# A change to a kernel

A Trainium2 kernel in Tile for eight cores. Each change is traced through the code before it is run; then its result is given, and at the end why.

## The inputs

From the reference program:

~~~python
kernel_name = 'mk_seq_preln_d2_jaxref_r8_714adf'
~~~

The reference program's inputs, by name, type and shape, before any split over the cores:

~~~text
L0_attn_x: bfloat16 [8, 512, 128]
L0_attn_w_in: bfloat16 [128, 128]
L0_attn_log_lambda: bfloat16 [128]
L0_attn_w_out: bfloat16 [128, 128]
L0_attn_D_skip: bfloat16 [128]
L0_attn_ln1_g: bfloat16 [128]
L0_attn_ln1_b: bfloat16 [128]
L0_attn_ln2_g: bfloat16 [128]
L0_attn_ln2_b: bfloat16 [128]
L0_attn_w1: bfloat16 [256, 128]
L0_attn_b1: bfloat16 [256]
L0_attn_w2: bfloat16 [128, 256]
L0_attn_b2: bfloat16 [128]
L0_ffn_router_w: bfloat16 [8, 128]
L0_ffn_w1: bfloat16 [8, 256, 128]
L0_ffn_w2: bfloat16 [8, 128, 256]
L1_attn_Wq: bfloat16 [128, 128]
L1_attn_Wk: bfloat16 [128, 128]
L1_attn_Wv: bfloat16 [128, 128]
L1_attn_Wo: bfloat16 [128, 128]
L1_ffn_gate_w: bfloat16 [128, 8]
L1_ffn_bias: bfloat16 [8]
L1_ffn_up_w: bfloat16 [8, 128, 512]
L1_ffn_up_b: bfloat16 [8, 512]
L1_ffn_down_w: bfloat16 [8, 512, 128]
L1_ffn_down_b: bfloat16 [8, 128]
L1_ffn_sw_up: bfloat16 [128, 512]
L1_ffn_sb_up: bfloat16 [512]
L1_ffn_sw_down: bfloat16 [512, 128]
L1_ffn_sb_down: bfloat16 [128]
~~~

## The kernel

This version passes the check below. Parts that the changes do not touch are left out, as marked.

~~~python
import concourse.bass as bass
from concourse import mybir
from concourse.replica_groups import get_cc_xor_peer_info
F32 = mybir.dt.float32
BF = mybir.dt.bfloat16
AF = mybir.ActivationFunctionType
OP = mybir.AluOpType
AX = mybir.AxisListType
PSUM = bass.MemoryType.PSUM
EPS = 1e-5
LNEXP = "natural_log_exp_and_others"
GELU = "gelu_and_others"
def input_shard_spec():
    return {"L0_attn_x": (("core_a", "core_b", "hbm"), None, None)}
def kernel(tc, ins, outs):
    body(tc, ins, outs)
def body(tc, ins, outs):
    nc = tc.nc
    out = outs[0]
    ENG = mybir.EngineType
    md = tc.manual_schedule(engines={ENG.Activation, ENG.SP, ENG.PE, ENG.DVE})
    md.__enter__()
    mc = tc.manual_schedule(engines={ENG.Pool})
    mc.__enter__()
    T = 512
    NT = 4
    with (
        tc.tile_pool(name="const", bufs=1) as cp,
        tc.tile_pool(name="act", bufs=1) as ap,
        tc.tile_pool(name="work", bufs=2) as wp,
    ):
        x_nat = cp.tile([128, NT, 128], BF, name="x_nat")
        wa = cp.tile([128, 6, 128], BF, name="wa")
        fw1T = cp.tile([128, 1, 2048], BF, name="fw1T")
        fw2T = cp.tile([128, 2, 1024], BF, name="fw2T")
        upw = cp.tile([128, 9, 512], BF, name="upw")
        dww = cp.tile([128, 9, 4, 128], BF, name="dww")
# ... lines 38 to 42 left out
        wq4 = cp.tile([128, 4, 128], BF, name="wq4")
# ... lines 44 to 48 left out
        ubc = cp.tile([128, 9, 512], BF, name="ubc")
        nc.sync.dma_start(ubc[:, 8, :], ins["L1_ffn_sw_up"][:][0:1, :].to_broadcast([128, 512]))
        nc.sync.dma_start(ubc[:, 0:8, :], ins["L1_ffn_up_w"][:][:, 0:1, :].rearrange("e h i -> h e i").to_broadcast([128, 8, 512]))
        nc.sync.dma_start(dww[:, 8, :, :], ins["L1_ffn_sw_down"][:].rearrange("(c p) h -> p c h", p=128))
        nc.sync.dma_start(upw[:, 0:8, :], ins["L1_ffn_up_w"][:].rearrange("e h i -> h e i"))
        nc.sync.dma_start(dww[:, 0:8, :, :].rearrange("p e c h -> p (e c) h"), ins["L1_ffn_down_w"][:].rearrange("e (c p) h -> p (e c) h", p=128))
        vca = cp.tile([128, 4], BF, name="vca")
        vcb = cp.tile([128, 4], BF, name="vcb")
        def col(eng, tl, i, nme, w=1):
            eng.dma_start(tl[:, i:i + w], ins[nme][:].rearrange("(w d) -> d w", w=w), allow_slow_non_contiguous=True)
        col(nc.scalar, vca, 0, "L0_attn_ln1_g")
        col(nc.scalar, vca, 1, "L0_attn_ln1_b")
        nc.scalar.preload_act_table_set(LNEXP)
        eps1 = cp.tile([128, 1], F32, name="eps1")
        nc.vector.memset(eps1[:], EPS)
        eps2 = cp.tile([128, 1], F32, name="eps2")
        nc.vector.memset(eps2[:], EPS * EPS / (1 + EPS))
        wz = cp.tile([128, 128], BF, name="wz")
        nc.vector.memset(wz[:], 0.0)
        ident = cp.tile([128, 128], BF, name="ident")
        nc.gpsimd.memset(ident[:], 0.0)
        nc.gpsimd.affine_select(ident[:], ident[:], [[-1, 128]], OP.not_equal, 1.0, base=0, channel_multiplier=1)
        col(nc.gpsimd, vca, 2, "L0_attn_log_lambda")
        col(nc.gpsimd, vca, 3, "L0_attn_D_skip")
        col(nc.gpsimd, vcb, 0, "L0_attn_ln2_g")
        col(nc.gpsimd, vcb, 1, "L0_attn_ln2_b")
        lmn = cp.tile([128, 2], F32, name="lmn")
        nc.gpsimd.tensor_scalar(lmn[:, 0:1], vca[:, 2:3], 0.0, None, OP.min)
        nc.gpsimd.tensor_scalar(lmn[:, 1:2], vca[:, 2:3], -1.0, 0.0, OP.mult, OP.min)
        col(nc.gpsimd, vcb, 2, "L0_attn_b1", 2)
        b2r = cp.tile([1, 128], BF, name="b2r")
        nc.gpsimd.dma_start(b2r[:], ins["L0_attn_b2"][:].rearrange("(o d) -> o d", o=1))
        ones = cp.tile([1, 128], BF, name="ones")
        nc.vector.memset(ones[:], 1.0)
        vrow = cp.tile([8, 128], BF, name="vrow")
        nc.gpsimd.dma_start(vrow[:], ins["L0_ffn_router_w"][:])
        gw = cp.tile([128, 8], BF, name="gw")
        nc.gpsimd.dma_start(gw[:], ins["L1_ffn_gate_w"][:])
        gwb = cp.tile([128, 8], BF, name="gwb")
        nc.gpsimd.dma_start(gwb[:], ins["L1_ffn_gate_w"][:][0:1, :].to_broadcast([128, 8]))
        gbias = cp.tile([1, 8], BF, name="gbias")
        nc.gpsimd.dma_start(gbias[:], ins["L1_ffn_bias"][:].rearrange("(o d) -> o d", o=1))
        dbias = cp.tile([9, 128], BF, name="dbias")
        nc.gpsimd.dma_start(dbias[0:8, :], ins["L1_ffn_down_b"][:])
        nc.gpsimd.dma_start(dbias[8:9, :], ins["L1_ffn_sb_down"][:].rearrange("(o d) -> o d", o=1))
        cmask = cp.tile([128, 128], BF, name="cmask")
        nc.gpsimd.memset(cmask[:], 0.0)
        nc.gpsimd.affine_select(cmask[:], cmask[:], [[-1, 128]], OP.is_ge, -1e30, base=0, channel_multiplier=1)
        VA = ap.tile([128, NT, 16, 9], BF, name="VA")
        nc.gpsimd.memset(VA[:], 1.0)
        gm = cp.tile([128, 4], BF, name="gm")
# ... lines 100 to 102 left out
        nhalf = cp.tile([128, 1], F32, name="nhalf")
        nc.gpsimd.memset(nhalf[:], -0.5)
        vc = cp.tile([128, 8], F32, name="vc")
        g1, b1l, lgl, Dsk, g2 = (vc[:, i:i + 1] for i in range(5))
        def stats(srcs, nme):
            n = len(srcs)
            st = wp.tile([128, n, 6], F32, name="st_" + nme)
            mv = wp.tile([128, n, 2], F32, name="mv_" + nme)
            for i, s in enumerate(srcs):
                nc.vector.bn_stats(st[:, i, :], s)
                nc.vector.bn_aggr(mv[:, i, :], st[:, i, :])
            return mv
        def rstd(mv, n, nme, eps=None):
            r = wp.tile([128, n], F32, name="r_" + nme)
            nc.scalar.activation(r[:], mv[:, :, 1], AF.Ln, bias=(eps or eps1)[:])
            nc.scalar.activation(r[:], r[:], AF.Exp, scale=-0.5)
            return r
        def norm(dst, src, mv, r, i, eng=None):
            (eng or nc.vector).tensor_scalar(dst, src, mv[:, i, 0:1], r[:, i:i + 1], OP.subtract, OP.mult)
        rwT = cp.tile([128, 8], BF, name="rwT")
        wqT = cp.tile([128, 4, 128], BF, name="wqT")
        wkm = cp.tile([128, 4, 128], BF, name="wkm")
        nc.gpsimd.memset(wkm[:], 0.0)
        z1T = ap.tile([128, T], BF, name="z1T")
        acc = ap.tile([128, NT, 128], F32, name="acc")
        waT = cp.tile([128, 6, 128], BF, name="waT")
        with tc.tile_pool(name="psA", bufs=1, space=PSUM) as pa:
            def pt(shape=None, dt=F32):
                return pa.tile(shape or [128, 512], dt, name="pa", tag="pa", bufs=4)
            wt2 = pa.tile([128, 1024], BF, name="wt2")
            wmt = pa.tile([128, 512], F32, name="wm")
            def fl(n):
                for _ in range(n):
                    nc.tensor.matmul(wmt[:, 0:128], wz[:], wz[:], start=True, stop=True, skip_group_check=True)
            H = (0, 1)
            zr = ap.tile([128, NT, 128], BF, name="zr")
            z0 = ap.tile([128, NT, 128], BF, name="z0")
            st0 = wp.tile([128, NT, 6], F32, name="st0")
            mv0 = wp.tile([128, NT, 2], F32, name="mv0")
            r2 = wp.tile([128, NT], F32, name="r2")
            r1 = wp.tile([128, NT], F32, name="r1")
            g1p = cp.tile([128, 1], F32, name="g1p")
            dgD = cp.tile([128, 128], BF, name="dgD")
            nmr = cp.tile([128, NT], F32, name="nmr")
            lsum = cp.tile([128, 1], F32, name="lsum")
            lam2 = cp.tile([128, 2], F32, name="lam2")
            woT = cp.tile([128, 128], BF, name="woT")
            w1g = cp.tile([128, 2, 128], BF, name="w1g")
            b1p = cp.tile([128, 2], F32, name="b1p")
# ... lines 152 to 155 left out
            for h in H:
                for t in (2 * h, 2 * h + 1):
                    nc.vector.bn_stats(st0[:, t, :], x_nat[:, t, :])
                for t in (2 * h, 2 * h + 1):
                    nc.vector.bn_aggr(mv0[:, t, :], st0[:, t, :])
                hs = slice(2 * h, 2 * h + 2)
                nc.scalar.activation(r2[:, hs], mv0[:, hs, 1], AF.Ln, bias=eps2[:])
                if h == 0:
# ... lines 164 to 167 left out
            nc.vector.tensor_copy(vc[:, 0:4], vca[:])
            nc.vector.tensor_scalar(g1p[:], vca[:, 0:1], float((1 + EPS) ** -0.5), None, OP.mult)
            nc.vector.tensor_add(lsum[:], lmn[:, 0:1], lmn[:, 1:2])
            zps = []
# ... lines 172 to 175 left out
            for h in H:
                zp = pt([128, 1024], BF)
                for i in range(2):
# ... lines 179 to 182 left out
                    if t == 1:
                        nc.vector.tensor_scalar(lam2[:], lmn[:], lsum[:], None, OP.mult)
                    nc.tensor.transpose(zp[:, i * 128:(i + 1) * 128], zr[:, t, :], ident[:])
                    fl(1)
                zps.append(zp)
            nc.vector.tensor_copy(waT[:, 0, :], wt1[:, 0:128])
            nc.vector.scalar_tensor_tensor(nmr[:], mv0[:, :, 0], -1.0, r1[:], OP.mult, OP.mult)
            nc.vector.tensor_scalar(woT[:], wt1[:, 128:256], lam2[:, 1:2], None, OP.mult)
            nc.vector.tensor_scalar(dgD[:], ident[:], Dsk, None, OP.mult)
            us = []
            for h in H:
                u = ap.tile([128, 256], BF, name="u%d" % h)
                nc.scalar.activation(u[:], zps[h][:, 0:256], AF.Identity, bias=b1l, scale=g1p[:])
                us.append(u)
            hps = [pa.tile([128, 4, 128], F32, name="hp", tag="hp", bufs=2) for _ in H]
            ys = []
            prev = 0.0
            for h in H:
                up = pt()
                nc.tensor.matmul(up[:, 0:256], waT[:, 0, :], us[h][:], start=True, stop=True)
                y = ap.tile([128, 256], BF, name="ys%d" % h)
                nc.vector.tensor_tensor_scan(y[:], lam2[:, 0:1].to_broadcast([128, 256]), up[:, 0:256], prev, OP.mult, OP.add)
                prev = y[:, 255:256]
                ys.append(y)
                if h == 0:
                    fl(2)
# ... lines 209 to 216 left out
            mvh = [wp.tile([128, 2, 2], F32, name="mvh%d" % h) for h in H]
            sth = [wp.tile([128, 2, 6], F32, name="sth%d" % h) for h in H]
            rh = [wp.tile([128, 2], F32, name="rh%d" % h) for h in H]
            for h in H:
                hp = hps[h]
                for i in range(2):
                    sl = slice(i * 128, (i + 1) * 128)
                    nc.tensor.matmul(hp[:, i, :], us[h][:, sl], dgD[:], start=i == 0, stop=False, skip_group_check=True)
                nc.tensor.matmul(hp[:, 0:2, :], ident[:], z0[:, 2 * h:2 * h + 2, :], start=False, stop=False, skip_group_check=True)
                if h == 0:
                    fl(2)
                for i in range(2):
                    sl = slice(i * 128, (i + 1) * 128)
                    nc.tensor.matmul(hp[:, i, :], ys[h][:, sl], woT[:], start=False, stop=True, skip_group_check=True)
                for i in range(2):
                    nc.vector.bn_stats(sth[h][:, i, :], hp[:, i, :])
# ... lines 233 to 251 left out
            for h in H:
                h2 = ap.tile([128, 2, 128], BF, name="h2%d" % h)
# ... lines 254 to 260 left out
                h2T = ap.tile([128, 256], BF, name="h2T%d" % h)
# ... lines 262 to 264 left out
            for h in H:
                hid = [ap.tile([128, 256], BF, name="hid%d%d" % (h, c)) for c in range(2)]
# ... lines 267 to 276 left out
            for h in H:
# ... lines 278 to 280 left out
                stz = wp.tile([128, 2, 6], F32, name="stz%d" % h)
                mv = wp.tile([128, 2, 2], F32, name="mvz%d" % h)
# ... lines 283 to 291 left out
            for h in H:
                z1 = ap.tile([128, 2, 128], BF, name="z1%d" % h)
# ... lines 294 to 305 left out
        def stats_mv(h, nme):
            return (wp.tile([128, 2, 6], F32, name="st_%s%d" % (nme, h)), wp.tile([128, 2, 2], F32, name="mv_%s%d" % (nme, h)))
        with tc.tile_pool(name="psB", bufs=1, space=PSUM, reuse_waits="tile") as pb:
            def p2():
                return pb.tile([128, 2, 512], F32, name="p2", tag="p2", bufs=3)
            def p1(dt=F32):
                return pb.tile([128, 512] if dt == F32 else [128, 1024], dt, name="p1", tag="p1", bufs=2)
            hps, yps = [], {}
            def b_up(e):
                hp = p2()
                for h in range(2) if e == 0 else ():
                    for c in range(2):
                        nc.tensor.matmul(hp[:, c, h * 256:(h + 1) * 256], fw1T[:, 0, c * 128:(c + 1) * 128], z1T[:, h * 256:(h + 1) * 256],
                                         start=True, stop=True)
                for c in range(2) if e else ():
                    nc.tensor.matmul(hp[:, c, :], fw1T[:, 0, e * 256 + c * 128:e * 256 + (c + 1) * 128], z1T[:], start=True, stop=True)
                hps.append(hp)
            def b_down(e):
                ha = wp.tile([128, 2, T], BF, name="ha", bufs=3)
                nc.scalar.activation(ha[:], hps[e][:], AF.Gelu)
                yp = p1()
                for t in range(NT):
                    for c in range(2):
                        nc.tensor.matmul(yp[:, t * 128:(t + 1) * 128], ha[:, c, t * 128:(t + 1) * 128],
                                         fw2T[:, c, e * 128:(e + 1) * 128], start=c == 0, stop=c == 1)
                yps[e] = yp
            def b_add(e, ts):
                for t in ts:
                    nc.vector.scalar_tensor_tensor(acc[:, t, :], yps[e][:, t * 128:(t + 1) * 128], gate[:, t, e:e + 1], acc[:, t, :], OP.mult, OP.add)
# ... lines 335 to 338 left out
            lg = ap.tile([128, NT, 8], F32, name="lg")
            nc.vector.tensor_copy(lg[:].rearrange("p a b -> p (a b)"), lgp[:, 0:32])
            b_up(1)
            mx = ap.tile([128, NT, 8], F32, name="mx")
            for t in range(NT):
                nc.vector.max(mx[:, t, :], lg[:, t, :])
            m12 = ap.tile([128, NT], F32, name="m12")
            nc.vector.tensor_add(m12[:], mx[:, :, 0], mx[:, :, 1])
            mk = ap.tile([128, NT, 8], F32, name="mk")
            nc.vector.tensor_tensor(mk[:], lg[:], mx[:, :, 1:2].to_broadcast([128, NT, 8]), OP.is_ge)
            dl = ap.tile([128, NT, 8], F32, name="dl")
            nc.vector.scalar_tensor_tensor(dl[:], m12[:].unsqueeze(2).to_broadcast([128, NT, 8]), -0.5, lg[:], OP.mult, OP.add)
            tg = ap.tile([128, NT, 8], F32, name="tg")
            gate = ap.tile([128, NT, 8], F32, name="gate")
# ... lines 353 to 363 left out
            def statc(h):
                st, mv = stats_mv(h, "c")
                for i in range(2):
                    nc.vector.bn_stats(st[:, i, :], acc[:, 2 * h + i, :])
                for i in range(2):
                    nc.vector.bn_aggr(mv[:, i, :], st[:, i, :])
                mvs.append(mv)
# ... lines 371 to 378 left out
            z2n = [ap.tile([128, 128], BF, name="z2n%d" % t) for t in range(NT)]
# ... lines 380 to 383 left out
        x3 = ap.tile([128, NT, 128], F32, name="x3")
        z3h = [ap.tile([128, 256], BF, name="z3h%d" % h) for h in range(2)]
        evd = [nc.dram_tensor("evd%d" % h, [7, 2, 128, 128], BF) for h in range(2)]
        zts = [ap.tile([128, 128], BF, name="zts%d" % t) for t in range(NT)]
        for t in range(NT):
            nc.gpsimd.memset(zts[t][:, 0:1], 1.0)
        gwd = cp.tile([128, 8], F32, name="gwd")
        gwh = cp.tile([128, 8], BF, name="gwh")
        gwl = cp.tile([128, 8], BF, name="gwl")
# ... lines 393 to 401 left out
        with tc.tile_pool(name="psM", bufs=1, space=PSUM, reuse_waits="tile") as pmm:
            def pm(dt=F32):
                return pmm.tile([128, 512] if dt == F32 else [128, 1024], dt, name="pm", tag="pm", bufs=1)
            def po():
                return pmm.tile([128, 512], F32, name="po", tag="po", bufs=1)
            psS = tc.tile_pool(name="psS", bufs=1, space=PSUM, reuse_waits="tile")
            pc = psS.__enter__()
            def psu():
                return pc.tile([128, 2, 512], F32, name="psu", tag="psu", bufs=3)
            AC, VC = nc.scalar.copy, nc.vector.tensor_copy
            z2h = [ap.tile([128, 256], BF, name="z2h%d" % h) for h in range(2)]
            QT = [ap.tile([128, 256], BF, name="QT%d" % h) for h in range(2)]
            KT = ap.tile([128, 4, T], BF, name="KT")
            def z2T(h, eng):
                zp = pm(BF)
                for i in range(2):
                    nc.tensor.transpose(zp[:, i * 128:(i + 1) * 128], z2n[2 * h + i][:], ident[:])
                eng(z2h[h][:], zp[:, 0:256])
            def q_mm(h, dst):
                nc.tensor.matmul(dst, wqT[:, 0, :], z2h[h][:], start=True, stop=True)
            def k_mm(h, a, dst):
                for i in range(2):
                    nc.tensor.matmul(dst[:, i * 256:(i + 1) * 256], wkm[:, 2 * a + i, :], z2h[h][:], start=True, stop=True)
            def v_mm(h, dst):
                for i in range(2):
                    nc.tensor.matmul(dst[:, i * 128:(i + 1) * 128], z2h[h][:, i * 128:(i + 1) * 128], wqT[:, 2, :], start=True, stop=True)
            def q_cp(h, src):
                nc.vector.tensor_scalar(QT[h][:], src, float(8 ** -0.5), None, OP.mult)
            def k_cp(h, a, src, eng):
                eng(KT[:, 2 * a:2 * a + 2, h * 256:(h + 1) * 256], src.rearrange("p (i w) -> p i w", i=2))
            def v_cp(h, src, eng):
                eng(VA[:, 2 * h:2 * h + 2, :, 0:8], src.rearrange("p (t h d) -> p t h d", t=2, h=16))
            QM = {t: ap.tile([128, 4, 128], BF, name="QM%d" % t) for t in range(NT)}
            def q_mask(t):
                nc.gpsimd.tensor_tensor(QM[t][:], QT[t // 2][:, (t % 2) * 128:(t % 2 + 1) * 128].unsqueeze(1).to_broadcast([128, 4, 128]),
                                        gm[:].unsqueeze(2).to_broadcast([128, 4, 128]), OP.mult)
# ... lines 438 to 454 left out
            rs.append(rstd(mvs[1], 2, "c1"))
            k_cp(0, 1, k1[:, 0, :], AC)
            v_cp(0, vp[:, 0:256], AC)
            for t in (2, 3):
                norm(z2n[t][:], acc[:, t, :], mvs[1], rs[1], t - 2)
            pts = {}
            sk = [0]
            hooks = {}
            tl = {}
            def units(qt):
                W = (qt + 1) * 128
                hpb = 512 // W
                nb = 4 // hpb
                nm = wp.tile([128, 16], F32, name="nm")
                nm0 = wp.tile([128, 16], F32, name="nm0", bufs=1)
                P = wp.tile([128, 16, W], BF, name="P%d" % qt, bufs=1)
                PT = wp.tile([128, 16 * (qt + 1), 128], BF, name="PT%d" % qt, bufs=1)
                pts[qt] = PT
                for b in range(nb):
                    n4 = 4 * hpb
                    for a in range(2):
                        if qt == 2:
                            for g in range(2):
                                gg = 2 * a + g
                                p = b * 4 + gg
                                sv = ps1()[:, 0:W]
                                nc.tensor.matmul(sv, QM[qt][:, gg, :], KT[:, b, 0:W], start=True, stop=False, skip_group_check=True)
                                nc.tensor.matmul(sv[:, W - 128:W], ident[:], cmask[:], start=False, stop=True, skip_group_check=True)
                                nc.vector.tensor_reduce(nm[:, p:p + 1], sv, AX.X, OP.max, negate=True)
                                nc.scalar.activation(P[:, p, :], sv, AF.Exp, bias=nm[:, p:p + 1])
                            after(qt, b, a, P, PT, n4)
                            continue
                        first = sk[0] == 0
                        if first:
                            svs = [u.rearrange("p (i w) -> p i w", w=W) for u in (s0, s1)]
                        else:
                            sv = psu()[:, :, 0:hpb * W].rearrange("p g (i w) -> p g i w", w=W)
                            svs = [sv[:, g] for g in range(2)]
                        for g in range(2):
                            gg = 2 * a + g
                            gs = slice(32 * gg, 32 * gg + 32)
                            for i in range(hpb):
                                if first:
                                    nc.tensor.matmul(svs[g][:, i, :], QT[0][gs, 128:256], KT[gs, b * hpb + i, 0:W],
                                                     start=i == 0, stop=False, skip_group_check=True, tile_position=(32 * gg, 0))
                                else:
                                    nc.tensor.matmul(svs[g][:, i, :], QM[qt][:, gg, :], KT[:, b * hpb + i, 0:W], start=i == 0, stop=False, skip_group_check=True)
                            nc.tensor.matmul(svs[g][:, :, W - 128:W], ident[:], cmask[:].unsqueeze(1).to_broadcast([128, hpb, 128]),
                                             start=False, stop=True, skip_group_check=True)
                        p0 = (b * 4 + 2 * a) * hpb
                        if not first:
                            nc.vector.tensor_reduce(nm[:, p0:p0 + 2 * hpb].rearrange("p (g i) -> p g i", g=2), sv, AX.X, OP.max, negate=True)
                        for g in range(2):
                            nmx = nm0 if first and g else nm
                            if first:
                                nc.vector.tensor_reduce(nmx[:, g * hpb:(g + 1) * hpb], svs[g], AX.X, OP.max, negate=True)
                            for i in range(hpb):
                                p = p0 + g * hpb + i
                                nc.scalar.activation(P[:, p, :], svs[g][:, i, :], AF.Exp, bias=nmx[:, p:p + 1])
                        after(qt, b, a, P, PT, n4)
            def after(qt, b, a, P, PT, n4):
                if a == 1:
                    nc.sync.dma_start_transpose(PT[:, b * n4 * (qt + 1):(b + 1) * n4 * (qt + 1), :],
                                                P[:, b * n4:(b + 1) * n4, :].rearrange("p h w -> p (h w)"))
                for hk in hooks.get(sk[0], []):
                    hk()
                sk[0] += 1
            def warm(tile_, n):
                for _ in range(n):
                    nc.tensor.matmul(tile_[:], ident[:], KT[:, 0, :], start=True, stop=True, skip_group_check=True)
            def tPV(qt, b, dst=None):
                hpb = 512 // ((qt + 1) * 128)
                PT = pts[qt]
                if b == 0:
                    tl["o", qt] = dst or po()
                o = tl["o", qt]
                for g in range(4):
                    for i in range(hpb):
                        p = (b * 4 + g) * hpb + i
                        h = 4 * g + b * hpb + i
                        for kt in range(qt + 1):
                            nc.tensor.matmul(o[:, h * 9:h * 9 + 9], PT[:, p * (qt + 1) + kt, :], VA[:, kt, h, :],
                                             start=b == 0 and g == 0 and i == 0 and kt == 0, stop=kt == qt, skip_group_check=True)
            def tN(qt):
                ov = tl["o", qt][:, 0:144].rearrange("p (h d) -> p h d", h=16)
                rc = wp.tile([128, 16], F32, name="rc")
                nc.vector.reciprocal(rc[:], ov[:, :, 8])
                on = wp.tile([128, 16, 8], BF, name="on")
                nc.vector.tensor_mul(on[:], ov[:, :, 0:8], rc[:].unsqueeze(2).to_broadcast([128, 16, 8]))
                tl["on", qt] = on
            def tT(qt, eng=None):
                op_ = pm(BF)
                nc.tensor.transpose(op_[:, 0:128], tl["on", qt][:].rearrange("p h d -> p (h d)"), ident[:])
                oT = wp.tile([128, 128], BF, name="oT")
                (eng or VC)(oT[:], op_[:, 0:128])
                tl["oT", qt] = oT
            def tX(qt, act=False, split=False):
                wo = pm()
                nc.tensor.matmul(wo[:, 0:128], tl["oT", qt][:], wqT[:, 3, :], start=True, stop=True)
                nc.vector.tensor_add(x3[:, qt, :], acc[:, qt, :], wo[:, 0:128])
                mv = stats([x3[:, qt, :]], "t")
                zt = zts[qt]
                if act:
                    r = rstd(mv, 1, "t")
                    tl["n", qt] = lambda: norm(zt[:, 1:128], x3[:, qt, 1:128], mv, r, 0)
                    return
                r = wp.tile([128, 1], F32, name="r_t2")
                nc.gpsimd.tensor_scalar(r[:], mv[:, 0, 1:2], EPS, None, OP.add)
                nc.gpsimd.tensor_tensor(r[:], r[:], nhalf[:], OP.pow)
                tl["n", qt] = lambda: norm(zt[:, 1:128], x3[:, qt, 1:128], mv, r, 0, None if split else nc.gpsimd)
                if not split:
                    tl["n", qt]()
            TL = [[1, 3], [0, 2]]
            WHERE = {t: (h, i) for h in range(2) for i, t in enumerate(TL[h])}
            def tZ(qt):
                h, i = WHERE[qt]
                zq = pm(BF)
                nc.tensor.transpose(zq[:, 0:128], zts[qt][:], ident[:])
                nc.vector.tensor_copy(z3h[h][:, i * 128:(i + 1) * 128], zq[:, 0:128])
            h1 = {}
            def h1b():
                h1["qv"], h1["k"] = po(), pm()
                q_mm(1, h1["qv"][:, 0:256])
                k_mm(1, 0, h1["k"][:])
                q_cp(1, h1["qv"][:, 0:256])
                q_mask(3)
                q_mask(0)
                q_mask(2)
                k_cp(1, 0, h1["k"][:], AC)
            def h1c():
                k = pm()
                k_mm(1, 1, k[:])
                k_cp(1, 1, k[:], VC)
            def h1d():
                v_mm(1, h1["qv"][:, 256:512])
                v_cp(1, h1["qv"][:, 256:512], VC)
            hooks.update({
                0: [lambda: z2T(1, VC)],
                1: [h1b],
                3: [h1c],
                4: [h1d],
                8: [lambda: tPV(1, 0)],
                9: [lambda: tPV(1, 1)],
                12: [lambda: tN(1)],
                13: [lambda: tT(1), lambda: tPV(3, 0), lambda: tPV(3, 1)],
                14: [lambda: tX(1), lambda: tPV(3, 2)],
                15: [lambda: tPV(3, 3)],
                16: [lambda: tN(3), lambda: tZ(1)],
                17: [lambda: tT(3, AC)],
                19: [lambda: tX(3, True)],
                20: [lambda: tl["n", 3](), lambda: warm(pm(), 4)],
                21: [lambda: tZ(3), lambda: tPV(2, 0), lambda: warm(pm(), 4)],
            })
            for qt in (1, 3, 0):
                units(qt)
            psS.__exit__(None, None, None)
            psS = tc.tile_pool(name="psT", bufs=1, space=PSUM, reuse_waits="tile")
            pc1 = psS.__enter__()
            def ps1():
                return pc1.tile([128, 512], F32, name="ps1", tag="ps1", bufs=6)
            units(2)
            nc.scalar.preload_act_table_set(GELU)
            psS.__exit__(None, None, None)
            psD = tc.tile_pool(name="psD", bufs=1, space=PSUM, reuse_waits="tile")
            pd = psD.__enter__()
            def d2():
                return pd.tile([128, 2, 512], F32, name="d2", tag="d2", bufs=2)
            def d1():
                return pd.tile([128, 512], F32, name="d1", tag="d1", bufs=2)
            mines = [ap.tile([128, 128], BF, name="mine%d" % t) for t in range(NT)]
            ORDERS = [[0, 1, 2, 8, 3, 4, 5, 6, 7], [0, 1, 2, 3, 4, 5, 6, 7, 8]]
            st = [{}, {}]
            def router(h):
                z3 = z3h[h]
                w9 = wp.tile([128, 2, 9], BF, name="w9")
                nc.gpsimd.memset(w9[:], 1.0)
                lgp = pm()
                for t in range(2):
                    nc.tensor.matmul(lgp[:, t * 8:t * 8 + 8], z3[:, t * 128:(t + 1) * 128], gwh[:], start=True, stop=False)
                    nc.tensor.matmul(lgp[:, t * 8:t * 8 + 8], z3[:, t * 128:(t + 1) * 128], gwl[:], start=False, stop=True)
                sc = wp.tile([128, 2, 8], F32, name="sc")
                nc.scalar.activation(sc[:].rearrange("p a b -> p (a b)"), lgp[:, 0:16], AF.Tanh, scale=0.5)
                yield
                nc.vector.tensor_scalar(sc[:], sc[:], 0.5, 0.5, OP.mult, OP.add)
                yield
                mx2 = wp.tile([128, 2, 8], F32, name="mx2")
                for t in range(2):
                    nc.vector.max(mx2[:, t, :], sc[:, t, :])
                yield
                den = wp.tile([128, 2, 1], F32, name="den")
                nc.vector.scalar_tensor_tensor(den[:], mx2[:, :, 0:1], 1e-6, mx2[:, :, 1:2], OP.add, OP.add)
                yield
                nc.vector.reciprocal(den[:], den[:])
                yield
                scd = wp.tile([128, 2, 8], F32, name="scd")
                nc.vector.tensor_mul(scd[:], sc[:], den[:].to_broadcast([128, 2, 8]))
                yield
                w2g = wp.tile([128, 2, 8], F32, name="w2g")
                for t in range(2):
                    nc.vector.scalar_tensor_tensor(w2g[:, t, :], sc[:, t, :], mx2[:, t, 1:2], scd[:, t, :], OP.is_ge, OP.mult)
                st[h]["w2g"] = w2g
                st[h]["acc2"] = wp.tile([128, 2, 128], F32, name="acc2")
                yield
                nc.vector.tensor_copy(w9[:, :, 0:8], w2g[:])
                st[h]["w9"] = w9
            def routerT(h):
                wtb = pm(BF)
                for t in range(2):
                    nc.tensor.transpose(wtb[0:9, t * 128:(t + 1) * 128], st[h]["w9"][:, t, :], ident[:])
                wT = wp.tile([9, 256], BF, name="wT")
                st[h]["wT"] = wT
                nc.vector.tensor_copy(wT[:], wtb[0:9, 0:256])
            gens = []
            def step(n=1):
                for _ in range(n):
                    if gens:
                        try:
                            next(gens[0])
                        except StopIteration:
                            gens.pop(0)
            def d_up(h, e):
                ha = wp.tile([128, 4, 256], BF, name="hb2", bufs=4)
                hp = d2()
                for c in range(4):
                    nc.tensor.matmul(hp[:, c // 2, (c % 2) * 256:(c % 2 + 1) * 256], upw[:, e, c * 128:(c + 1) * 128], z3h[h][:], start=True, stop=True)
                nc.scalar.activation(ha[:].rearrange("p (a c) t -> p a (c t)", a=2), hp[:], AF.Gelu)
                st[h][e] = ha
            def d_down(h, e):
                ha, acc2, w2g = st[h][e], st[h]["acc2"], st[h]["w2g"]
                yp = d1()
                for t in range(2):
                    ysl = yp[:, t * 128:(t + 1) * 128]
                    if e == 8:
                        nc.tensor.matmul(ysl, st[h]["wT"][:, t * 128:(t + 1) * 128], dbias[:], start=True, stop=False)
                    for c in range(4):
                        nc.tensor.matmul(ysl, ha[:, c, t * 128:(t + 1) * 128], dww[:, e, c, :], start=c == 0 and e != 8, stop=c == 3)
                for t in range(2):
                    ysl = yp[:, t * 128:(t + 1) * 128]
                    if e == 8:
                        if t == 0:
                            nc.vector.tensor_add(acc2[:].rearrange("p a b -> p (a b)"), acc2[:].rearrange("p a b -> p (a b)"), yp[:, 0:256])
                    elif e == 0:
                        nc.vector.tensor_scalar(acc2[:, t, :], ysl, w2g[:, t, e:e + 1], None, OP.mult)
                    else:
                        nc.vector.scalar_tensor_tensor(acc2[:, t, :], ysl, w2g[:, t, e:e + 1], acc2[:, t, :], OP.mult, OP.add)
                    step()
            def d_fin(h):
                acc2 = st[h]["acc2"]
                am = wp.tile([128, 2], F32, name="am")
                nc.vector.tensor_reduce(am[:], acc2[:], AX.X, OP.max, apply_absolute_value=True)
                yield
                nc.vector.tensor_scalar(am[:], am[:], 1e-5, None, OP.add)
                yield
                nc.vector.reciprocal(am[:], am[:])
                yield
                for t in range(2):
                    nc.vector.scalar_tensor_tensor(mines[TL[h][t]][:], acc2[:, t, :], am[:, t:t + 1], x3[:, TL[h][t], :], OP.mult, OP.add)
            ITEMS = [(h, e) for h in range(2) for e in ORDERS[h]]
            def dense(hooks):
                n = len(ITEMS)
                for k in range(n + 2):
                    if k < n:
                        d_up(*ITEMS[k])
                    for hk in hooks.get(k, []):
                        hk()
                    if k >= 2:
                        d_down(*ITEMS[k - 2])
                        if k - 2 == n // 2 - 1:
                            gens.append(d_fin(0))
                gens.append(d_fin(1))
                step(20)
            def start(h):
                gens.append(router(h))
                step()
            dense({0: [lambda: tPV(0, 0, d1()), lambda: tN(0), lambda: start(0), lambda: step(10), lambda: warm(d1(), 1)],
                   1: [lambda: tT(0), lambda: tPV(2, 1), lambda: warm(d1(), 2)],
                   2: [lambda: tX(0), lambda: tPV(2, 2)],
                   4: [lambda: routerT(0), lambda: tPV(2, 3), lambda: tN(2)],
                   5: [lambda: tT(2)],
                   6: [lambda: tZ(0), lambda: tX(2, split=True)],
                   7: [lambda: tl["n", 2]()],
                   8: [lambda: tZ(2)],
                   9: [lambda: start(1)],
                   10: [lambda: step(2)],
                   14: [lambda: routerT(1)]})
            psD.__exit__(None, None, None)
        def store(h):
            t0 = TL[h][0]
            dst = out[1:8, :, :].rearrange("r (a b p) d -> r a b (p d)", a=2, b=2)
            dst = dst[:, :, 1] if h == 0 else dst[:, :, 0]
            nc.sync.dma_start(dst, evd[h][:].rearrange("r i p d -> r i (p d)"))
        def own(t):
            nc.sync.dma_start(out[0, t * 128:(t + 1) * 128, :], mines[t][:])
        GO = TL[0] + TL[1]
        with tc.collective(replica_groups=[list(range(8))], shared_outs=[e[:] for e in evd], sems=2) as cc:
            for arm in tc.SwitchCoreId([ENG.Pool, ENG.SP], n=128):
                me = arm.logical % 8
                if me == 0:
# ... lines 753 to 762 left out
                    store(1)
                else:
                    info = get_cc_xor_peer_info(arm.logical, me, node_id_4=arm.node_id_4)
                    for t in GO:
                        h, i = WHERE[t]
                        cc.remote_dma(evd[h][me - 1, i], mines[t][:], remote_sem=cc.sems[h], pid=info.peer_pid,
                                      routing_id=info.peer_routing_id, dma_engine_mask=info.peer_dma_mask)
        mc.__exit__(None, None, None)
        md.__exit__(None, None, None)
~~~

## The check

Each version is built for the chip and then run in the instruction-level simulator with its race detector on. The run must end, and the outputs must be finite and agree with the reference within bounds. A version can fail by a data race, a semaphore race, a deadlock, NaN or inf, wrong values, a read of memory that it has not written, or a refusal by the build. The simulator fills memory that was never written with NaN and refuses most reads of bytes that still belong to an earlier tile. Tile gives a tile its slot at its first write; tiles of one tag take their slots in the order in which the code first writes them, while other ready work may be reordered; a deadlock over slots is found when the kernel is built.

## Change 1, to the kernel above

~~~diff
--- before.py
+++ after.py
@@ -3,6 +3,8 @@
 from concourse.replica_groups import get_cc_xor_peer_info
 F32 = mybir.dt.float32
 BF = mybir.dt.bfloat16
+I32 = mybir.dt.int32
+U32 = mybir.dt.uint32
 AF = mybir.ActivationFunctionType
 OP = mybir.AluOpType
 AX = mybir.AxisListType
@@ -63,6 +65,9 @@
         nc.vector.memset(eps1[:], EPS)
         eps2 = cp.tile([128, 1], F32, name="eps2")
         nc.vector.memset(eps2[:], EPS * EPS / (1 + EPS))
+        pri = cp.tile([1, 8], F32, name="pri")
+        for e in range(8):
+            nc.vector.memset(pri[:, e:e + 1], e / 16)
         wz = cp.tile([128, 128], BF, name="wz")
         nc.vector.memset(wz[:], 0.0)
         ident = cp.tile([128, 128], BF, name="ident")
@@ -622,25 +627,50 @@
             def d1():
                 return pd.tile([128, 512], F32, name="d1", tag="d1", bufs=2)
             mines = [ap.tile([128, 128], BF, name="mine%d" % t) for t in range(NT)]
-            ORDERS = [[0, 1, 2, 8, 3, 4, 5, 6, 7], [0, 1, 2, 3, 4, 5, 6, 7, 8]]
+            SH = 8
             st = [{}, {}]
-            def router(h):
+            def route_mm(h):
                 z3 = z3h[h]
-                w9 = wp.tile([128, 2, 9], BF, name="w9")
-                nc.gpsimd.memset(w9[:], 1.0)
                 lgp = pm()
                 for t in range(2):
                     nc.tensor.matmul(lgp[:, t * 8:t * 8 + 8], z3[:, t * 128:(t + 1) * 128], gwh[:], start=True, stop=False)
                     nc.tensor.matmul(lgp[:, t * 8:t * 8 + 8], z3[:, t * 128:(t + 1) * 128], gwl[:], start=False, stop=True)
                 sc = wp.tile([128, 2, 8], F32, name="sc")
                 nc.scalar.activation(sc[:].rearrange("p a b -> p (a b)"), lgp[:, 0:16], AF.Tanh, scale=0.5)
-                yield
+                w9 = wp.tile([128, 2, 9], BF, name="w9")
+                nc.gpsimd.memset(w9[:, :, 8:9], 1.0)
+                st[h].update(sc=sc, w9=w9)
+            def route_mask(h):
+                sc = st[h]["sc"]
                 nc.vector.tensor_scalar(sc[:], sc[:], 0.5, 0.5, OP.mult, OP.add)
                 yield
                 mx2 = wp.tile([128, 2, 8], F32, name="mx2")
                 for t in range(2):
                     nc.vector.max(mx2[:, t, :], sc[:, t, :])
                 yield
+                mk2 = wp.tile([128, 2, 8], BF, name="mk2")
+                nc.vector.tensor_tensor(mk2[:], sc[:], mx2[:, :, 1:2].to_broadcast([128, 2, 8]), OP.is_ge)
+                st[h].update(mx2=mx2, mk2=mk2)
+                yield
+            def key_mm(h):
+                kp = pm()
+                for t in range(2):
+                    nc.tensor.matmul(kp[0:1, 0:8], st[h]["w9"][:, 0, 8:9], st[h]["mk2"][:, t, :], start=t == 0, stop=t == 1)
+                st[h]["kp"] = kp
+            def route_idx(h):
+                key = wp.tile([1, 8], F32, name="key")
+                nc.vector.scalar_tensor_tensor(key[:], st[h]["kp"][0:1, 0:8], 0.0, pri[:], OP.is_gt, OP.add)
+                yield
+                srt = wp.tile([1, 8], F32, name="srt")
+                nc.vector.max(srt[:], key[:])
+                yield
+                idx = wp.tile([1, 16], U32, name="idx")
+                nc.vector.max_index(idx[:, 0:8], srt[:], key[:])
+                nc.vector.tensor_scalar(idx[:, 8:16].bitcast(I32), srt[:], 1.0, None, OP.is_lt)
+                st[h]["idx"] = idx
+                yield
+            def route_w(h):
+                sc, mx2, w9 = st[h]["sc"], st[h]["mx2"], st[h]["w9"]
                 den = wp.tile([128, 2, 1], F32, name="den")
                 nc.vector.scalar_tensor_tensor(den[:], mx2[:, :, 0:1], 1e-6, mx2[:, :, 1:2], OP.add, OP.add)
                 yield
@@ -650,13 +680,12 @@
                 nc.vector.tensor_mul(scd[:], sc[:], den[:].to_broadcast([128, 2, 8]))
                 yield
                 w2g = wp.tile([128, 2, 8], F32, name="w2g")
-                for t in range(2):
-                    nc.vector.scalar_tensor_tensor(w2g[:, t, :], sc[:, t, :], mx2[:, t, 1:2], scd[:, t, :], OP.is_ge, OP.mult)
+                nc.vector.tensor_mul(w2g[:], scd[:], st[h]["mk2"][:])
+                yield
+                nc.vector.tensor_copy(w9[:, :, 0:8], w2g[:])
                 st[h]["w2g"] = w2g
                 st[h]["acc2"] = wp.tile([128, 2, 128], F32, name="acc2")
                 yield
-                nc.vector.tensor_copy(w9[:, :, 0:8], w2g[:])
-                st[h]["w9"] = w9
             def routerT(h):
                 wtb = pm(BF)
                 for t in range(2):
@@ -667,37 +696,62 @@
             gens = []
             def step(n=1):
                 for _ in range(n):
-                    if gens:
+                    while gens:
                         try:
                             next(gens[0])
+                            break
                         except StopIteration:
                             gens.pop(0)
-            def d_up(h, e):
-                ha = wp.tile([128, 4, 256], BF, name="hb2", bufs=4)
+            def slots(h, eng, lo, hi):
+                _, v = nc.values_load_multi_w_load_instructions(
+                    st[h]["idx"][0:1, lo:hi].bitcast(I32), engines=[eng], min_val=0, max_val=7,
+                    skip_runtime_bounds_check_because="indices of the maxima of eight entries")
+                for k in range(lo, hi):
+                    st[h][eng, k] = v[k - lo]
+            def d_up(h, k):
+                ha = wp.tile([128, 4, 256], BF, name="hb2", bufs=5)
                 hp = d2()
+                e = slice(SH, SH + 1) if k == SH else bass.ds(st[h][ENG.PE, k], 1)
                 for c in range(4):
                     nc.tensor.matmul(hp[:, c // 2, (c % 2) * 256:(c % 2 + 1) * 256], upw[:, e, c * 128:(c + 1) * 128], z3h[h][:], start=True, stop=True)
                 nc.scalar.activation(ha[:].rearrange("p (a c) t -> p a (c t)", a=2), hp[:], AF.Gelu)
-                st[h][e] = ha
-            def d_down(h, e):
-                ha, acc2, w2g = st[h][e], st[h]["acc2"], st[h]["w2g"]
+                st[h]["ha", k] = ha
+            def d_down(h, k, nstep=1):
+                ha, acc2, w2g = st[h]["ha", k], st[h]["acc2"], st[h]["w2g"]
                 yp = d1()
+                e = slice(SH, SH + 1) if k == SH else bass.ds(st[h][ENG.PE, k], 1)
+                if k == SH:
+                    for t in range(2):
+                        nc.tensor.matmul(yp[:, t * 128:(t + 1) * 128], st[h]["wT"][:, t * 128:(t + 1) * 128], dbias[:],
+                                         start=t == 0, stop=False, skip_group_check=True)
                 for t in range(2):
-                    ysl = yp[:, t * 128:(t + 1) * 128]
-                    if e == 8:
-                        nc.tensor.matmul(ysl, st[h]["wT"][:, t * 128:(t + 1) * 128], dbias[:], start=True, stop=False)
                     for c in range(4):
-                        nc.tensor.matmul(ysl, ha[:, c, t * 128:(t + 1) * 128], dww[:, e, c, :], start=c == 0 and e != 8, stop=c == 3)
+                        nc.tensor.matmul(yp[:, t * 128:(t + 1) * 128], ha[:, c, t * 128:(t + 1) * 128], dww[:, e, c, :],
+                                         start=c == 0 and t == 0 and k != SH, stop=c == 3, skip_group_check=True)
+                if k == SH:
+                    nc.vector.tensor_copy(acc2[:].rearrange("p a b -> p (a b)"), yp[:, 0:256])
+                    step(nstep)
+                    return
                 for t in range(2):
-                    ysl = yp[:, t * 128:(t + 1) * 128]
-                    if e == 8:
-                        if t == 0:
-                            nc.vector.tensor_add(acc2[:].rearrange("p a b -> p (a b)"), acc2[:].rearrange("p a b -> p (a b)"), yp[:, 0:256])
-                    elif e == 0:
-                        nc.vector.tensor_scalar(acc2[:, t, :], ysl, w2g[:, t, e:e + 1], None, OP.mult)
-                    else:
-                        nc.vector.scalar_tensor_tensor(acc2[:, t, :], ysl, w2g[:, t, e:e + 1], acc2[:, t, :], OP.mult, OP.add)
-                    step()
+                    nc.vector.scalar_tensor_tensor(acc2[:, t, :], yp[:, t * 128:(t + 1) * 128], w2g[:, t, bass.ds(st[h][ENG.DVE, k], 1)],
+                                                   acc2[:, t, :], OP.mult, OP.add)
+                    step(nstep)
+            def d_extra(h):
+                def flag(k):
+                    return nc.values_load(st[h]["idx"][0:1, 8 + k:9 + k].bitcast(I32), min_val=0, max_val=1,
+                                          skip_runtime_bounds_check_because="result of a comparison")
+                def pair(k):
+                    slots(h, ENG.PE, k, k + 2)
+                    slots(h, ENG.DVE, k, k + 2)
+                    for i in range(2):
+                        d_up(h, k + i)
+                    for i in range(2):
+                        d_down(h, k + i, 0)
+                f4, f6 = flag(4), flag(6)
+                with tc.If(f4 == 0, preferred_fallthrough_block=False):
+                    pair(4)
+                    with tc.If(f6 == 0, preferred_fallthrough_block=False):
+                        pair(6)
             def d_fin(h):
                 acc2 = st[h]["acc2"]
                 am = wp.tile([128, 2], F32, name="am")
@@ -709,34 +763,66 @@
                 yield
                 for t in range(2):
                     nc.vector.scalar_tensor_tensor(mines[TL[h][t]][:], acc2[:, t, :], am[:, t:t + 1], x3[:, TL[h][t], :], OP.mult, OP.add)
-            ITEMS = [(h, e) for h in range(2) for e in ORDERS[h]]
-            def dense(hooks):
-                n = len(ITEMS)
-                for k in range(n + 2):
-                    if k < n:
-                        d_up(*ITEMS[k])
-                    for hk in hooks.get(k, []):
-                        hk()
-                    if k >= 2:
-                        d_down(*ITEMS[k - 2])
-                        if k - 2 == n // 2 - 1:
-                            gens.append(d_fin(0))
-                gens.append(d_fin(1))
-                step(20)
-            def start(h):
-                gens.append(router(h))
-                step()
-            dense({0: [lambda: tPV(0, 0, d1()), lambda: tN(0), lambda: start(0), lambda: step(10), lambda: warm(d1(), 1)],
-                   1: [lambda: tT(0), lambda: tPV(2, 1), lambda: warm(d1(), 2)],
-                   2: [lambda: tX(0), lambda: tPV(2, 2)],
-                   4: [lambda: routerT(0), lambda: tPV(2, 3), lambda: tN(2)],
-                   5: [lambda: tT(2)],
-                   6: [lambda: tZ(0), lambda: tX(2, split=True)],
-                   7: [lambda: tl["n", 2]()],
-                   8: [lambda: tZ(2)],
-                   9: [lambda: start(1)],
-                   10: [lambda: step(2)],
-                   14: [lambda: routerT(1)]})
+                    yield
+            route_mm(0)
+            d_up(0, SH)
+            tPV(0, 0, d1())
+            tN(0)
+            gens.append(route_mask(0))
+            step(3)
+            tT(0)
+            key_mm(0)
+            tPV(2, 1)
+            gens.append(route_idx(0))
+            step(3)
+            tX(0)
+            tPV(2, 2)
+            gens.append(route_w(0))
+            step(5)
+            tPV(2, 3)
+            tN(2)
+            routerT(0)
+            tT(2, AC)
+            d_down(0, SH)
+            tX(2, split=True)
+            slots(0, ENG.PE, 0, 4)
+            d_up(0, 0)
+            d_up(0, 1)
+            tZ(0)
+            slots(0, ENG.DVE, 0, 4)
+            d_down(0, 0)
+            tl["n", 2]()
+            d_up(0, 2)
+            tZ(2)
+            d_down(0, 1)
+            route_mm(1)
+            d_up(0, 3)
+            gens.append(route_mask(1))
+            d_down(0, 2, 2)
+            d_up(1, SH)
+            key_mm(1)
+            gens.append(route_idx(1))
+            gens.append(route_w(1))
+            d_down(0, 3, 4)
+            d_extra(0)
+            step(9)
+            routerT(1)
+            slots(1, ENG.PE, 0, 4)
+            slots(1, ENG.DVE, 0, 4)
+            gens.append(d_fin(0))
+            d_up(1, 0)
+            d_down(1, SH)
+            d_up(1, 1)
+            d_down(1, 0)
+            d_up(1, 2)
+            d_down(1, 1)
+            d_up(1, 3)
+            d_down(1, 2)
+            d_down(1, 3)
+            step(9)
+            d_extra(1)
+            gens.append(d_fin(1))
+            step(9)
             psD.__exit__(None, None, None)
         def store(h):
             t0 = TL[h][0]
~~~

### Trace

1. The hunks in order.
   - New names `I32`, `U32`.
   - `pri`: [1, 8] F32, eight vector memsets of e/16.
   - `router` splits into `route_mm`, `route_mask`, `key_mm`, `route_idx` and `route_w`. New wp tiles are `mk2`, `key`, `srt` and `idx`. `kp` is a new tile of tag `pm` (one bank, bufs=1). The Pool memset of `w9` shrinks to column 8.
   - `step` continues to the next generator when one ends.
   - `slots` loads expert indices from `idx` into registers. `d_up` and `d_down` index `upw`, `dww` and `w2g` by register. `hb2` goes from 4 to 5 buffers.
   - `d_down` seeds `acc2` from the shared expert SH=8 and starts one group per bank.
   - `d_extra` holds two nested `tc.If`, reading flags 4 and 6.
   - `dense` with its hook table becomes a straight sequence, and the `warm` calls there go.

2. Selection arithmetic. `key` is `(kp > 0) + pri`. `kp` sums `mk2` over 128 partitions and both t, with the ones column `w9[:, 0, 8:9]` as stationary. An expert used by any token gets 1 + e/16, an unused one e/16, at most 7/16. All eight keys are distinct, so `max` sorts them and `max_index` gives a permutation of 0..7. Flag k is `srt < 1.0`, hence 1 exactly when slot k is unused. Could a used expert be skipped? Slots 0..3 always run. With flag 4 at 0 slots 4 and 5 run, and with flag 6 at 0 slots 6 and 7. Sorting puts every used slot before any unused one, so a skipped slot is unused. An unused expert that runs has `w2g` 0 from `scd * mk2`. Nothing is lost.

3. Who writes first. `idx[:, 0:8]` comes from `max_index`, `idx[:, 8:16]` from `tensor_scalar` written as I32, so all 16 entries are written before `slots`. `pri` is filled column by column in the constants section. `w9` column 8 is a Pool memset in `route_mm`, before `key_mm`; columns 0:8 come from `tensor_copy` in `route_w`, before `routerT`. `key_mm` reads column 8 only. No unwritten byte is read.

4. Generators, half 0. `route_mask` has three yields and `step(3)` runs all three, so `mk2` exists at `key_mm(0)`. The next `step(3)` pops the ended mask and runs `route_idx` to its third yield, so `kp` is consumed and `idx` complete. `step(5)` pops it and runs `route_w` to its fifth yield: `w9`, `w2g` and `acc2` exist before `routerT(0)` and `d_down(0, SH)`.

5. Generators, half 1. `d_down(0, 2, 2)` gives four steps: three of mask and one that empties the list. `key_mm(1)` follows. `d_down(0, 3, 4)` gives eight: three of `route_idx` and five of `route_w`. Thus `idx` and `acc2` of half 1 are ready before `slots(1, ...)`. `d_fin(0)` has five yields; `d_down(1, SH)` gives one step, `d_down(1, 0)` and `d_down(1, 1)` two each, five in all. It is appended after `d_extra(0)`, so it reads the finished `acc2`. `d_fin(1)` is appended after `d_extra(1)`, and `step(9)` finishes it. All four `mines` are written.

6. Tag `pm`, one slot. Does any tile wait on a reader that the code places after the next writer? The order is `lgp`, `op_` of tT(0), `kp`, `wo` of tX(0), `wtb`, tT(2), tX(2), tZ(0), tZ(2), `lgp` of half 1, `kp` of half 1, `wtb` of half 1. `kp` of half 0 is read by the `step(3)` before tX(0). `kp` of half 1 is read in `d_down(0, 3, 4)`, before `routerT(1)`. Each reader precedes the next writer.

7. Tag `hb2`, five slots. First writes run (0,SH), (0,0), (0,1), (0,2), (0,3), (1,SH), then (0,4) to (0,7), then (1,0). (1,SH) needs only (0,SH), which `d_down(0, SH)` has released. It stays live across `d_extra(0)`, and the extras use at most two slots at a time. Does (1,0) need the slot of (1,SH), whose `d_down(1, SH)` comes after `d_up(1, 0)`? A strict rotation would put both in slot 0. Tile allocates from a pool of free slots, and four slots are free once slots 0..3 and the extras are down. By that rule no cycle forms, though this is the tightest place in the ordering.

8. PSUM totals and the other tags. `d2` takes 2 × 2 banks, `d1` 2, `pm` 1, `po` 1: eight. `tPV(0, 0, d1())` holds one `d1` bank until `tN(0)`, which is issued before any `yp`. `d2` tiles are freed by the Gelu of the same `d_up`.

9. Accumulation in `d_down`. For an ordinary slot only t=0, c=0 has `start`. The Trainium skill's PSUM page states that a first matmul clears the bits of the whole 2 KiB bank over its quadrants, and a later matmul overwrites where the bit is clear. So t=1, c=0 overwrites columns 128:256 and c=1..3 add. For SH the bias matmul of t=0 starts, that of t=1 overwrites its clear columns, and the eight products add. M is 128, so all four quadrants are covered. The old `e == 0` product is gone, yet `tensor_copy` of SH seeds `acc2` before every expert in both halves.

10. Data order of tiles. `TL` is [[1, 3], [0, 2]]. Half 0 has `z3h[0]` from the hooks' tZ(1) and tZ(3). Half 1 needs tZ(0) and tZ(2): tZ(0) follows tX(0), which normalises on Pool, and tZ(2) follows `tl["n", 2]()`. `d_up(1, SH)` comes after both. `routerT(0)` precedes `d_down(0, SH)` and `routerT(1)` precedes `d_down(1, SH)`, so `wT` is ready.

11. Operand forms. `kp[0:1, 0:8]` is the only PSUM input of its vector operation. `upw[:, e, ...]` and `dww[:, e, c, :]` keep a middle dimension of one, 128 elements per partition, matching the outputs in count. `w2g[:, t, bass.ds(..., 1)]` is [128, 1]. The register bound 0..7 stays inside nine experts and eight gates. Whether the builder accepts a register-held pointer scalar the Trainium skill does not say; no printed line contradicts it.

12. Conditional blocks. Flags are loaded before the outer `If`. Index loads for pairs 4 and 6 lie inside the block that uses them. `nstep` of 0 keeps generators out of the branches, so no work that must run is placed under a condition. Tiles made inside are consumed inside, and Tile derives the waits. The removed `warm` matmuls produced nothing that is read.

13. Weighing. Values, write order and generator counts agree. The riskiest new access is the register-indexed expert read under `tc.If`, closed by `min_val=0, max_val=7` and by the `idx` write before `slots`. What remains is builder acceptance of those operands and the slot choice in step 7. The forecast is a pass.

Verdict before the run: it passes the check (chance of passing: 71 in 100).

### Result

The version passed the check.

## Why change 1 passed

A near version deadlocked:

~~~text
concourse.bass_interp.DeadlockException: Deadlock detected!
Tile hb2_1578 (needed by I-1567, BassTileConditionalBlock from kernel.py::751) is waiting for a slot of tag 'hb2' (without tag= or offset=, a tile's tag is its name) of pool 'work' (bufs=4); only 1 of that tag's slots is held (by hb2_1516), but this control-flow block can't start until as many are free as its body uses.
If the tiles on a line above must be live at the same time, raise bufs= for their tag or give some of them another tag.
Core 0, ins I-1662, InstMatmult from kernel.py::692 deadlocked waiting for instruction I-1567, BassTileConditionalBlock from kernel.py::751 to start in instruction I-1662
[cut]
~~~

From that version to this one:

~~~diff
--- before.py
+++ after.py
@@ -710,5 +710,5 @@
                     st[h][eng, k] = v[k - lo]
             def d_up(h, k):
-                ha = wp.tile([128, 4, 256], BF, name="hb2", bufs=4)
+                ha = wp.tile([128, 4, 256], BF, name="hb2", bufs=5)
                 hp = d2()
                 e = slice(SH, SH + 1) if k == SH else bass.ds(st[h][ENG.PE, k], 1)
~~~

The place most likely to break is tag `hb2` at `d_extra(0)`. `d_up(1, SH)` comes before that call and its reader `d_down(1, SH)` after it, so that tile is live across the conditional block. The outer `tc.If` holds `pair(4)` and, nested, `pair(6)`: four `d_up` calls, hence four `hb2` tiles.

The rule comes from the message: a control-flow block "can't start until as many are free as its body uses". That the `d_down` calls of `pair(4)` precede `pair(6)` did not save the near version.

With `bufs=4`, one slot is held, likely by (1, SH) as `hb2_1516`, and three are free. Three was not enough, and the body makes four tiles, so the demand is four. The block waits for a release that comes only from `d_down(1, SH)`, behind it. `I-1662`, a matmul, waits for block `I-1567`, which waits for the slot. That deadlock is over slots, so no program resulted.

`bufs=5` leaves exactly four free beside the held one, with no slack. At `d_extra(1)` every earlier `hb2` tile has been read, so five are free. The values hold because `idx` sorts used experts first and a skipped pair is unused.

On a chip. No chip run of this version is shown, and a pass in the simulator leaves that open.

The trace in hindsight. The forecast was right, but step 7, which examined `hb2`, cleared it by a wrong count. Step 7 is false in "the extras use at most two slots at a time": the outer block makes four tiles and had to find four slots free before starting. It is also false in "this is the tightest place in the ordering", said of (1,0): the block's start is tighter, needing all four slots that (1, SH) leaves. Step 12 saw the conditional but did not test its start against held slots. The generator counts, bank total of eight and key arithmetic recount correctly. The pass settles, for the checker, step 11's doubt over the register-indexed operands and step 7's over slot choice.

To carry over. When a change puts tiles of a rotating tag inside a Tile conditional and a tile of that tag that the body does not use is live across the block, count all the slots the whole body uses, nested block included, and add every such tile that is live across the block; the sum must fit `bufs`.
